# A change to a kernel

A Trainium2 kernel in Tile. Each change is traced through the code before it is run; then its result is given, and at the end why.

## The inputs

From the reference program:

~~~python
kernel_name = 'mk_decoder_postln_d1_seqx_r4_9ea57d'
~~~

The reference program's inputs, by name, type and shape:

~~~text
x: float32 [8, 256, 512]
ctx_2048: float32 [8, 256, 512]
mask_BxS2_ik0: int32 [8, 256]
L0_attn_W_Q: float32 [16, 512, 128]
L0_attn_W_K: float32 [16, 512, 128]
L0_attn_W_V: float32 [16, 512, 128]
L0_attn_W_O: float32 [16, 128, 512]
L0_attn_b_Q: float32 [16, 128]
L0_attn_b_K: float32 [16, 128]
L0_attn_b_V: float32 [16, 128]
L0_attn_b_O: float32 [512]
L0_xattn_Wq: float32 [512, 512]
L0_xattn_bq: float32 [512]
L0_xattn_Wk: float32 [512, 512]
L0_xattn_bk: float32 [512]
L0_xattn_Wv: float32 [512, 512]
L0_xattn_bv: float32 [512]
L0_xattn_Wo: float32 [512, 512]
L0_xattn_bo: float32 [512]
L0_xattn_ln_gamma: float32 [512]
L0_xattn_ln_beta: float32 [512]
L0_xattn_residual_scale: float32 []
L0_ffn_w1: float32 [2048, 512]
L0_ffn_b1: float32 [2048]
L0_ffn_gamma: float32 [2048]
L0_ffn_beta: float32 [2048]
L0_ffn_w2: float32 [512, 2048]
L0_ffn_b2: float32 [512]
~~~

## The kernel

This version passes the check below. Parts that the changes do not touch are left out, as marked.

~~~python
from bisect import insort
from contextlib import ExitStack
import math
import concourse.bass as bass
import concourse.tile as tile
from concourse import mybir
from concourse.masks import make_identity
from concourse._compat import with_exitstack
F32 = mybir.dt.float32
F32R = mybir.dt.float32r
BF16 = mybir.dt.bfloat16
F16 = mybir.dt.float16
I32 = mybir.dt.int32
AF = mybir.ActivationFunctionType
ALU = mybir.AluOpType
AX = mybir.AxisListType
B, S, D = 8, 256, 512
NH, DH = 16, 128
XH, XD = 16, 32
FF = 2048
NTOK = B * S
NT = NTOK // 128
NBP = 4
NHP = NH // 2
HP = 1024
MAGIC = 12582912.0
HALF = 1536.0
WARM = 14
MASKED = -1e30
EPS = 1e-5
E50 = math.exp(50.0)
EM50 = math.exp(-50.0)
PLAN = {
# ... lines 34 to 36 left out
    "off": {"c": {0: -8, 3: -8, 4: 26, 5: 10, 6: -12, 7: 5, 8: 5, 9: -3}, "f": {0: -6, 2: 8, 4: 7, 7: 4, 8: 8, 9: -9, 10: -12, 11: -1, 12: -14, 13:
# ... lines 38 to 44 left out
        -5}},
    "lim": {"wqraw": 1, "kvp": 2, "kvs": 4, "cr": 2, "woraw": 1, "x1T": 2, "tp": 3, "qst": 2, "qp": 4, "kx": 1, "vx": 1, "u": 2, "rr": 1, "den": 2,
        "pt": 2, "sc": 2, "av": 1, "rp": 2, "cT": 4, "d": 4, "xq": 2, "xT": 3, "xo": 1, "b1r": 1, "xx": 1, "h": 4, "hq": 3, "hT": 2, "y": 3, "up": 2,
        "dn": 3},
# ... lines 49 to 51 left out
SCHED = {
    "first": (
        "Q000 Q100 Q001 WK w00 u00 Q101 w10 u10 WV r00 R00 BA r10 Q010 Q011 w01 u01 H00 L00 Q110 R10 Q111 w11 u11 H10 L10 r01 V0 v0 V1 v1 "
        "X0 V2 v2 V3 v3 X1 R01 H01 L01 r11 R11 H11 L11 f0 f2 BW"
    ),
    "unit": (
        "Q000 s00 Q001 a00 s01 a01 w00 Q010 u00 S0 BA s10 r00 Q011 m0 o00- o01- a10 w01 d00- R00 X0 s11 r01 H00 x0 a11 "
        "o10- Q100 S1 Q101 u01 o11- w10 d01- L00 n0 m1 R01 r10 H01 BP N0 u10 R10 L01 x1 BK Q110 n1 Q111 w11 t00 d11- "
        "t01 V0 v0 BV H10 c01 k01 u11 r11 V1 v1 c00 V2 k00 N1 X1 f0 z00 G0 z01 y0 t10 t11 c10 R11 c11 V3 H11 l0 k10 k11 "
        "L10 L11 v2 z10 z11 G1 y1 d10- v3 BW f2 l1"
    ),
}
def f32(ap):
    return ap.bitcast(F32)
@with_exitstack
def decoder_kernel(ctx: ExitStack, tc: tile.TileContext, a, out):
    nc = tc.nc
    PSUM = bass.MemoryType.PSUM
    DRAM = bass.MemoryType.DRAM
    const = ctx.enter_context(tc.tile_pool(name="const", bufs=1))
    keep = ctx.enter_context(tc.tile_pool(name="keep", bufs=2))
    self_attn = ExitStack()
    sb = self_attn.enter_context(tc.tile_pool(name="sb", bufs=2))
    dram = ctx.enter_context(tc.tile_pool(name="dram", bufs=1, space=DRAM))
    pp = self_attn.enter_context(tc.tile_pool(name="pp", bufs=2, space=PSUM))
    BUFS = {"w": 5, "xt": 2, "raw": 3, "rf": 3, "rh": 3, "ve": 3, "vf": 3, "wf": 3, "sw": 3, "u": 4, "aw": 2, "e": 2, "sg": 2, "wt": 3, "z": 2,
            "bc": 3, "bv": 2, "sm": 8}
    PBUFS = {"pj": 3, "sc": 1, "wt": 2, "z": 1, "po": 1}
    mark, ends = [0], {}
    def in_order(names):
        ins = list(nc.cur_bb.bb.instructions)
        new = ins[mark[0]:]
        mark[0] = len(ins)
        for i in new:
            e = str(i.engine).split(".")[-1]
            if e in names:
                if e in ends:
                    tc.add_manual_dep(i, ends[e].name, mybir.DependencyInfo(mybir.DependencyClass.NoSync, mybir.DependencyReason.DATA), reason="order")
                ends[e] = i
    def T(tag, shape, dt=F32, name=None):
        return (keep if tag in ("w", "xt") else sb).tile(shape, dt, name=name or tag, tag=tag, bufs=BUFS.get(tag, 1))
    def PS(tag, shape):
        return pp.tile(shape, F32, name="p" + tag, tag="p" + tag, bufs=PBUFS[tag])
    ident = const.tile([128, 128], F32, name="ident")
    make_identity(nc, ident)
    ones = sb.tile([128, 128], F32, name="ones", tag="ones", bufs=1)
    nc.vector.memset(ones, 1.0)
    nhalf = const.tile([128, 1], F32, name="nhalf")
    nc.vector.memset(nhalf, -0.5)
    magic = const.tile([128, 1], F32, name="magic")
    nc.vector.memset(magic, MAGIC)
    acc = const.tile([128, NT, 512], F32, name="acc")
    half = const.tile([128, 1], F32, name="half")
    nc.vector.memset(half, HALF)
    unhalf = const.tile([128, 128], F16, name="unhalf")
    nc.vector.memset(unhalf, -HALF / 128)
    csum = const.tile([128, 512], F16, name="csum")
    wscale = const.tile([128, 4], F32, name="wscale")
    absum = sb.tile([128, 2, 8], F32, name="absum", tag="absum", bufs=1)
    a1s = const.tile([128, NT], F32, name="a1s")
    ctab = sb.tile([128, 1, 256], F32, name="ctab", tag="ctab", bufs=1)
    stab = sb.tile([128, 1, 256], F32, name="stab", tag="stab", bufs=1)
    bqk = sb.tile([128, 2, NH], F32, name="bqk", tag="bqk", bufs=1)
    bkx = const.tile([128, 4], F32, name="bkx")
    bqx = const.tile([128, 4], F32, name="bqx")
    rsc = const.tile([128, 3], F32, name="rsc")
    mki = sb.tile([128, B, 2], I32, name="mki", tag="mki", bufs=1)
    mkf = const.tile([128, B, 2], F32, name="mkf")
    xs = [dram.tile([128, 2, 4, 512], F32R, name=f"xs{i}") for i in range(NBP)]
    ks = [dram.tile([128, 4, 512], F32, name=f"ks{i}") for i in range(NBP)]
    vs = [dram.tile([128, 2, 512], F32, name=f"vs{b}") for b in range(B)]
    wq_s = [dram.tile([128, 8192], (BF16, F16)[i], name=f"wq{i}") for i in range(2)]
    def mm3(ps, lh, ll, rh, rl, first, last):
        nc.tensor.matmul(ps, lh, rh, start=first, stop=False)
        nc.tensor.matmul(ps, lh, rl, start=False, stop=False)
        nc.tensor.matmul(ps, ll, rh, start=False, stop=last)
    def raw_load(src):
        raw = T("raw", [128, 1024])
        nc.sync.dma_start(raw, src)
        return raw
    def split(hi, lo, raw, eng):
        nc.vector.tensor_copy(hi, raw)
        eng.tensor_tensor(lo, raw, f32(hi), ALU.subtract)
    def split_w(raw, tag="w"):
        w = T(tag, [128, 2, 1024], F32R)
        split(w[:, 0], w[:, 1], raw, nc.vector)
        return w
    def load_w(src):
        return split_w(raw_load(src))
    def x_raws(src):
        sf = src.rearrange("p k c -> p (k c)")
        return [raw_load(sf[:, 1024 * i : 1024 * i + 1024]) for i in range(2)]
    def x_split(t, raw, i, eng):
        tf = t.rearrange("p h k c -> p h (k c)")
        cs = slice(1024 * i, 1024 * i + 1024)
        split(tf[:, 0, cs], tf[:, 1, cs], raw, eng)
    def load_x(src, eng):
        raws = x_raws(src)
        t = T("xt", [128, 2, 4, 512], F32R)
        for i in range(2):
            x_split(t, raws[i], i, eng)
        return t
    def bcast(tag, name, n=512):
        t = T(tag, [128, n], name=name)
        nc.sync.dma_start(t, a[name].to_broadcast([128, n]))
        return t
    def wchunk(wi, c):
        return raw_load(a[f"w{wi + 1}T"][:, 1024 * c : 1024 * c + 1024])
    def wq_abs(raw, wi, c):
        nc.scalar.activation(raw, raw, AF.Abs, accum_out=absum[:, wi, c : c + 1])
    def wq_tot(wi):
        wq_t[wi] = T("sm", [128, 1], name="tot")
        nc.vector.tensor_reduce(wq_t[wi], absum[:, wi], AX.X, ALU.add)
    def wq_mean(wi):
        ps = PS("pj", [128, 512])
        nc.tensor.matmul(ps[:, 0:1], ones, wq_t[wi], start=True, stop=True)
        nc.vector.tensor_scalar(wscale[:, wi : wi + 1], ps[:, 0:1], 1.0 / (FF * D), 1e-5, ALU.mult, ALU.max)
        nc.vector.reciprocal(wscale[:, 2 + wi : 3 + wi], wscale[:, wi : wi + 1])
    def wq_round(raw, wi, c):
        nc.vector.tensor_scalar(raw, raw, wscale[:, 2 + wi : 3 + wi], 1.0, ALU.mult, ALU.min)
        nc.vector.tensor_scalar(raw, raw, -1.0, MAGIC, ALU.max, ALU.add)
        q = T("bc", [128, 1024], (BF16, F16)[wi], name="wqt")
        nc.vector.tensor_scalar(q, raw, -MAGIC, None, ALU.add)
        nc.sync.dma_start(wq_s[wi][:, 1024 * c : 1024 * c + 1024], q)
    wq_t = {}
    def setup_consts():
        nc.sync.dma_start(ctab[:, 0], a["ctab"])
        nc.sync.dma_start(stab[:, 0], a["stab"])
        nc.sync.dma_start(bqk, a["bqk"])
    def setup_late():
        nc.sync.dma_start(bkx, a["bkx"])
        nc.sync.dma_start(bqx, a["bqx"])
        nc.sync.dma_start(mki, a["maskT"])
        nc.sync.dma_start(rsc[:, 0:1], a["rs"].to_broadcast([128, 1]))
    def setup_late2():
        nc.vector.tensor_scalar(rsc[:, 0:1], rsc[:, 0:1], 0.0, 0.3, ALU.max, ALU.min)
        nc.vector.tensor_tensor(rsc[:, 1:2], rsc[:, 0:1], rsc[:, 0:1], ALU.mult)
        nc.vector.tensor_copy(mkf, mki)
        nc.vector.tensor_scalar(mkf, mkf, 0.5, E50, ALU.is_gt, ALU.mult)
        nc.vector.tensor_scalar(mkf, mkf, EM50, None, ALU.max)
    def init_acc(bp):
        ts_ = slice(4 * bp, 4 * bp + 4)
        nc.sync.dma_start(acc[:, ts_], a["xn"][:, ts_])
    hw, kv0 = {}, {}
    def load_hp(hp, n, raw=None):
        hw.setdefault(hp, {})[n] = split_w(raw_load(a[n][hp]) if raw is None else raw)
        if n == "wV":
            bvh = T("bv", [128, 256])
            nc.sync.dma_start(bvh, a["bV"][:, 256 * hp : 256 * hp + 256].to_broadcast([128, 256]))
            hw[hp]["bv"] = bvh
    def v3(t):
        return t.rearrange("p (b c) -> p b c", b=2)
    class Unit:
        def __init__(self, hp, bp):
            self.hp, self.bp = hp, bp
            self.r, self.at, self.ps, self.sw, self.u, self.v = {}, {}, {}, {}, {}, {}
        def load(self):
            self.xt = T("xt", [128, 2, 4, 512], F32R)
            nc.sync.dma_start(f32(self.xt[:]), f32(xs[self.bp][:]))
        def first(self, k, raw, wraw):
            if k == 0:
                self.xt = T("xt", [128, 2, 4, 512], F32R)
                hw.setdefault(0, {})["wQ"] = T("w", [128, 2, 1024], F32R)
            w = hw[0]["wQ"].rearrange("p h (k c) -> p h k c", k=4)[:, :, k]
            wr, xr = wraw[:, 256 * k : 256 * k + 256], raw[:, 512 * (k % 2) : 512 * (k % 2) + 512]
            nc.vector.tensor_copy(w[:, 0], wr)
            nc.scalar.copy(self.xt[:, 0, k], xr)
            nc.vector.tensor_tensor(w[:, 1], wr, f32(w[:, 0]), ALU.subtract)
            nc.vector.tensor_tensor(self.xt[:, 1, k], xr, f32(self.xt[:, 0, k]), ALU.subtract)
        def xload(self):
            self.raws = x_raws(a["xT"][self.bp])
        def xsplit(self, i):
            if i == 0:
                self.xt = T("xt", [128, 2, 4, 512], F32R)
            x_split(self.xt, self.raws[i], i, nc.vector)
        def qk(self, h, i, half):
            w = hw[self.hp]["wK" if i else "wQ"].rearrange("p h (k c) -> p h k c", k=4)
            xt = self.xt
            if half == 0:
                self.ps[h, i] = PS("pj", [128, 512])
            ps = self.ps[h, i]
            cs = slice(128 * h, 128 * h + 128)
            for k in (2 * half, 2 * half + 1):
                mm3(ps, w[:, 0, k, cs], w[:, 1, k, cs], xt[:, 0, k], xt[:, 1, k], k == 0, k == 3)
        def bias(self, h, i):
            return bqk[:, i, 2 * self.hp + h : 2 * self.hp + h + 1]
        def swap(self, h, i):
            ps, bias = self.ps[h, i], self.bias(h, i)
            sw = T("sw", [128, 512])
            self.sw[h, i] = sw
            nc.scalar.activation(sw[0:64], ps[64:128], AF.Identity, bias=bias[64:128])
            nc.scalar.activation(sw[64:128], ps[0:64], AF.Identity, bias=bias[0:64])
        def rcos(self, h, i):
            u = T("u", [128, 512])
            self.u[h, i] = u
            nc.vector.scalar_tensor_tensor(v3(u), v3(self.ps.pop((h, i))), self.bias(h, i), ctab.to_broadcast([128, 2, 256]), ALU.add, ALU.mult)
        def rsin(self, h, i):
            sw = self.sw[h, i]
            nc.gpsimd.tensor_tensor(v3(sw), v3(sw), stab.to_broadcast([128, 2, 256]), ALU.mult)
        def radd(self, h, i):
            u, sw = v3(self.u[h, i]), v3(self.sw.pop((h, i)))
            if i == 0:
                self.r[h] = T("rf", [128, 2, 256]), T("rh", [128, 1536], F32R)
                nc.gpsimd.tensor_tensor(v3(self.r[h][0][:, 0]), u[:, :, 0:128], sw[:, :, 0:128], ALU.add)
                u, sw = u[:, :, 128:256], sw[:, :, 128:256]
            nc.gpsimd.tensor_tensor(u, u, sw, ALU.add)
        def parts(self, h, i):
            c, n = ((0, 256), (512, 512))[i]
            r = self.r[h][1]
            return [v3(r[:, c + n * j : c + n * j + n]) for j in range(2)]
        def rhi(self, h, i):
            u = v3(self.u[h, i])
            nc.scalar.copy(self.parts(h, i)[0], u if i else u[:, :, 128:256])
        def rlo(self, h, i):
            u = v3(self.u.pop((h, i)))
            hi, lo = self.parts(h, i)
            if i:
                nc.vector.tensor_copy(v3(self.r[h][0][:, 1]), u[:, :, 0:128])
            (nc.gpsimd if i else nc.vector).tensor_tensor(lo, u if i else u[:, :, 128:256], f32(hi), ALU.subtract)
        def vp(self, t):
            wv = hw[self.hp]["wV"].rearrange("p h (k c) -> p h k c", k=4)
            self.ps["v", t] = PS("pj", [128, 512])
            ps = self.ps["v", t]
            ts_ = slice(128 * t, 128 * t + 128)
            for k in range(4):
                mm3(ps[:, 0:256], self.xt[:, 0, k, ts_], self.xt[:, 1, k, ts_], wv[:, 0, k], wv[:, 1, k], k == 0, k == 3)
        def vev(self, t):
            ps, bv = self.ps.pop(("v", t))[:, 0:256], hw[self.hp]["bv"]
            if t % 2:
                nc.vector.tensor_tensor(self.v[t // 2][1], ps, bv, ALU.add)
            else:
                self.v[t // 2] = T("ve", [128, 2, 256], F32R), T("vf", [128, 256])
                self.u["v", t] = T("u", [128, 256], name="vtmp")
                nc.vector.tensor_tensor(self.u["v", t], ps, bv, ALU.add)
        def vsp(self, t):
            v, vt = self.v[t // 2][0], self.u.pop(("v", t))
            nc.scalar.copy(v[:, 0], vt)
            nc.gpsimd.tensor_tensor(v[:, 1], vt, f32(v[:, 0]), ALU.subtract)
        def sc(self, b2, h):
            (qh, ql), (kh, kl) = self.parts(h, 0), self.parts(h, 1)
            q0, k0 = [v3(self.r[h][0][:, i]) for i in range(2)]
            sc = PS("sc", [128, 384])
            nc.tensor.matmul(sc[:, 0:128], q0[:, b2], k0[:, b2], start=True, stop=True)
            mm3(sc[:, 128:384], qh[:, b2], ql[:, b2], kh[:, b2], kl[:, b2], True, True)
            self.ps["s", b2, h] = sc
        def sev(self, b2, h):
            if h == 0:
                self.at[b2] = [T("aw", [128, 2, 3, 128]), T("sg", [128, 2, 3, 128], BF16)]
            aw, sg = self.at[b2]
            sc3 = self.ps.pop(("s", b2, h)).rearrange("p (a c) -> p a c", a=3)
            nc.scalar.activation(aw[:, h], sc3, AF.Abs, scale=1.0 / math.sqrt(DH))
            nc.scalar.activation(sg[:, h], sc3, AF.Sign)
        def sel(self, b2):
            aw = self.at[b2][0]
            for blk in (0, 2):
                nc.gpsimd.affine_select(aw[:, :, blk], aw[:, :, blk], pattern=[[0, 2], [-1, 128]],
                                        compare_op=ALU.is_ge, fill=MASKED, base=0, channel_multiplier=1)
        def smax(self, b2):
            aw, sg = self.at[b2]
            nm = T("sm", [128, 2, 2], name="nm")
            nc.vector.tensor_reduce(nm[:, :, 0], aw[:, :, 0], AX.X, ALU.max, negate=True)
            nc.vector.tensor_reduce(nm[:, :, 1], aw[:, :, 1:3].rearrange("p h a c -> p h (a c)"), AX.X, ALU.max, negate=True)
            self.at[b2] = [aw, sg, nm]
        def sexp(self, b2):
            aw, sg, nm = self.at[b2]
            rd = T("sm", [128, 2, 2], name="rd")
            for h in range(2):
                for i, blk in ((0, slice(0, 1)), (1, slice(1, 3))):
                    nc.scalar.activation(aw[:, h, blk], aw[:, h, blk], AF.Exp, bias=nm[:, h, i : i + 1], accum_out=rd[:, h, i : i + 1])
            self.at[b2] = [aw, sg, rd]
        def ssum(self, b2):
            rd = self.at[b2][2]
            nc.vector.tensor_scalar(rd, rd, 1e-6, None, ALU.add)
            nc.vector.reciprocal(rd, rd)
        def snorm(self, b2):
            aw, sg, rd = self.at[b2]
            e = T("e", [128, 2, 3, 128])
            for h in range(2):
                for i, blk in ((0, slice(0, 1)), (1, slice(1, 3))):
                    nc.vector.scalar_tensor_tensor(e[:, h, blk], aw[:, h, blk], rd[:, h, i : i + 1], sg[:, h, blk], ALU.mult, ALU.mult)
            self.at[b2] = [e, {}]
        def tr(self, b2, h):
            e, wt = self.at[b2]
            wps = PS("wt", [128, 3, 128])
            for i in range(3):
                nc.tensor.transpose(wps[:, i], e[:, h, i], ident)
            wt[h] = wps
        def tcp(self, b2, h):
            wt, wf = T("wt", [128, 4, 128], F32R), T("wf", [128, 128])
            d = self.at[b2][1]
            nc.scalar.copy(wt[:, 0:2], d[h][:, 0:2])
            nc.scalar.copy(wf, d[h][:, 2])
            d[h] = (d[h], wt, wf)
        def tlo(self, b2, h):
            d = self.at[b2][1]
            ps, wt, wf = d[h]
            nc.vector.tensor_tensor(wt[:, 2:4], ps[:, 0:2], f32(wt[:, 0:2]), ALU.subtract)
            d[h] = (wt, wf)
        def zv(self, b2, h):
            if h == 0:
                self.ps["z", b2] = PS("z", [128, 2, 256])
            zps = self.ps["z", b2]
            (wt, wf), (v, vf) = self.at[b2][1][h], self.v[b2]
            vh = slice(128 * h, 128 * h + 128)
            mm3(zps[:, h], v[:, 0, vh], v[:, 1, vh], wt[:, 0:2], wt[:, 2:4], True, False)
            nc.tensor.matmul(zps[:, h, 128:256], vf[:, vh], wf, start=False, stop=True)
        def zhi(self, b2):
            z = T("z", [128, 2, 2, 256], F32R)
            nc.scalar.copy(z[:, 0], self.ps["z", b2])
            self.at[b2] = [z]
        def zlo(self, b2):
            z = self.at[b2][0]
            nc.vector.tensor_tensor(z[:, 1], self.ps.pop(("z", b2)), f32(z[:, 0]), ALU.subtract)
        def op(self, b2, t):
            z = self.at[b2][0]
            wo = hw[self.hp]["wO"].rearrange("p h (k c) -> p h k c", k=2)
            ps = PS(("po", "z")[t], [128, 512])
            ts_ = slice(128 * t, 128 * t + 128)
            for h in range(2):
                mm3(ps, z[:, 0, h, ts_], z[:, 1, h, ts_], wo[:, 0, h], wo[:, 1, h], h == 0, h == 1)
            self.ps["o", b2, t] = ps
        def oacc(self, b2, t):
            tt = 4 * self.bp + 2 * b2 + t
            nc.vector.tensor_tensor(acc[:, tt], acc[:, tt], self.ps.pop(("o", b2, t)), ALU.add)
    def kpart(w, k):
        v = w[k // 2].rearrange("p h (k c) -> p h k c", k=2)
        return v[:, 0, k % 2], v[:, 1, k % 2]
    def kproj(ps, xt, wk, m):
        mc = slice(128 * m, 128 * m + 128)
        for k in range(4):
            wh, wl = kpart(wk, k)
            mm3(ps, wh[:, mc], wl[:, mc], xt[:, 0, k], xt[:, 1, k], k == 0, k == 3)
    def vproj(ps, xt, wv, t):
        ts_ = slice(128 * t, 128 * t + 128)
        for k in range(4):
            wh, wl = kpart(wv, k)
            mm3(ps, xt[:, 0, k, ts_], xt[:, 1, k, ts_], wh, wl, k == 0, k == 3)
    units = [Unit(hp, bp) for hp in range(NHP) for bp in range(NBP)]
    def run(fs):
        for f in fs:
            f()
    ATT = {"s": "sc", "a": "sev", "S": "sel", "m": "smax", "x": "sexp", "n": "ssum", "N": "snorm", "t": "tr", "c": "tcp", "k": "tlo",
           "z": "zv", "y": "zhi", "l": "zlo", "o": "op", "d": "oacc"}
    PRJ = {"w": "swap", "u": "rcos", "r": "rsin", "R": "radd", "H": "rhi", "L": "rlo", "f": "vsp", "Q": "qk", "V": "vp", "v": "vev"}
    def emit(spec, u, p, q, extra):
        for w in spec.split():
            if w[0] in PRJ:
                if u is not None:
                    getattr(u, PRJ[w[0]])(*[int(c) for c in w[1:]])
            elif w[0] in ATT:
                x = q if w[-1] == "-" else p
                if x is not None:
                    getattr(x, ATT[w[0]])(*[int(c) for c in w[1:].rstrip("-")])
            else:
                run(extra.get(w, []))
    bo = {}
    def add_bo(t):
        nc.gpsimd.tensor_tensor(acc[:, t], acc[:, t], bo["t"], ALU.add)
    A0 = 6
    def background(ui):
        u = units[ui]
        ex = {k: [] for k in ("BA", "BK", "BV", "BW", "X0", "X1", "G0", "G1", "BP", "WK", "WV")}
        if ui == 0:
            ex["WK"].append(lambda: load_hp(0, "wK", first["wK"]))
            ex["WV"].append(lambda: load_hp(0, "wV", first["wV"]))
        nx = units[ui + 1] if ui + 1 < len(units) else None
        if nx is not None and nx.hp == 0:
            ex["BA"].append(nx.xload)
            for i in range(2):
                ex[f"X{i}"].append(lambda i=i: nx.xsplit(i))
        elif nx is not None:
            ex["BA"].append(nx.load)
        if u.hp == 0:
            ex["BA" if ui else "X1"].append(lambda: init_acc(u.bp))
            ex["BA" if ui else "X1"].append(lambda: nc.sync.dma_start(f32(xs[u.bp][:]), f32(u.xt[:])))
        for n, hp, k0, k1 in ([("wO", u.hp, "BA", "BW")], [], [("wQ", u.hp + 1, "BA", "BW")],
                              [("wK", u.hp + 1, "BA", "BK"), ("wV", u.hp + 1, "BV", "BW")])[u.bp]:
            if (ui or n == "wO") and hp < NHP:
                raws = {}
                ex[k0].append(lambda n=n, hp=hp, raws=raws: raws.update(w=raw_load(a[n][hp])))
                ex[k1].append(lambda n=n, hp=hp, raws=raws: load_hp(hp, n, raws["w"]))
        for u0, per, f in ((A0, 2, wq_abs), (A0 + 10, 1, wq_round)):
            if u0 <= ui < u0 + 16 // per:
                for j in range(per):
                    i = per * (ui - u0) + j
                    rr = {}
                    ex["BA"].append(lambda i=i, rr=rr: rr.update(w=wchunk(i // 8, i % 8)))
                    ex[f"G{j}"].append(lambda i=i, rr=rr, f=f: f(rr["w"], i // 8, i % 8))
        if ui == 1:
            ex["BA"].append(lambda: bo.update(t=bcast("bc", "bO")))
        if ui == len(units) - 2:
            ex["BA"].append(lambda: kv0.update(wk0r=raw_load(a["wkx"][:, 0:1024])))
            ex["BW"].append(lambda: kv0.update(wk0=split_w(kv0["wk0r"])))
        if ui == len(units) - 1:
            ex["BA"].append(lambda: kv0.update(cr=x_raws(a["ctxT"][0]), wk1r=raw_load(a["wkx"][:, 1024:2048])))
            def ctx_split(i):
                if i == 0:
                    kv0["ctx"] = T("xt", [128, 2, 4, 512], F32R)
                x_split(kv0["ctx"], kv0["cr"][i], i, (nc.vector, nc.gpsimd)[i])
                kv0[f"wv{i}r"] = raw_load(a["wvx"][:, 1024 * i : 1024 * i + 1024])
            for i in range(2):
                ex[f"X{i}"].append(lambda i=i: ctx_split(i))
            for k, n in (("BK", "wk1"), ("BV", "wv0"), ("BW", "wv1")):
                ex[k].append(lambda n=n: kv0.update({n: split_w(kv0[n + "r"])}))
        if ui == 4:
            ex["BA"].append(setup_late)
        if ui == 5:
            ex["G0"].append(setup_late2)
        if ui in (A0 + 8, A0 + 9):
            ex["G0"] += [lambda wi=wi: (wq_tot, wq_mean)[ui - A0 - 8](wi) for wi in range(2)]
        if A0 + 2 <= ui < A0 + 18:
            ex["BP"].append(lambda: add_bo(ui - A0 - 2))
        return ex
    warm = PS("po", [128, 512])
    for i in range(WARM):
        nc.tensor.matmul(warm[:, 0:128], ones, ident, start=True, stop=True)
    nc.scalar.copy(T("sm", [128, 1]), nhalf)
    wraw, xraw = T("raw", [128, 1024]), [T("raw", [128, 1024]) for i in range(2)]
    x0 = a["xT"][0].rearrange("p k c -> p (k c)")
    for k in range(4):
        nc.sync.dma_start(wraw[:, 256 * k : 256 * k + 256], a["wQ"][0][:, 256 * k : 256 * k + 256])
        nc.sync.dma_start(xraw[k // 2][:, 512 * (k % 2) : 512 * (k % 2) + 512], x0[:, 512 * k : 512 * k + 512])
    setup_consts()
    first = {}
    for n in ("wK", "wV"):
        first[n] = T("z", [128, 1024])
        nc.sync.dma_start(first[n], a[n][0])
    for k in range(4):
        units[0].first(k, xraw[k // 2], wraw)
    for ui, u in enumerate(units):
        emit(SCHED["unit" if ui else "first"], u, units[ui - 1] if ui > 0 else None, units[ui - 2] if ui > 1 else None, background(ui))
        if ui == 0:
            in_order(["PE", "Activation", "DVE", "Pool", "SP"])
    prev, before = (units[-1], units[-2]) if units else (None, None)
    in_order(["Activation", "DVE", "Pool", "SP"])
    wk, wv, ctx0 = [kv0[f"wk{i}"] for i in range(2)], [kv0[f"wv{i}"] for i in range(2)], kv0["ctx"]
    bv0 = bcast("aw", "bvx")
    tail = ["s00 a00 o00- d00-", "s01 a01 S0 m0 o01- d01-", "s10 a10 x0 o10- d10- n0 N0", "s11 a11 S1 o11- d11-", "t00 t01 c00 c01 k00 k01 m1 x1",
            "z00 z01 y0 l0 n1 N1", "t10 t11 c10 c11 k10 k11", "z10 z11 y1 l1"]
    ctx1 = load_x(a["ctxT"][1], nc.gpsimd)
    for i in range(8):
        ps = PS("pj", [128, 512])
        st = T("rh", [128, 512], name="kv")
        if i < 4:
            kproj(ps, ctx0, wk, i)
            nc.scalar.activation(st, ps, AF.Identity, bias=bkx[:, i : i + 1])
            nc.sync.dma_start(ks[0][:, i], st)
        else:
            vproj(ps, ctx0, wv, i - 4)
            nc.vector.tensor_tensor(st, ps, bv0, ALU.add)
            nc.sync.dma_start(vs[(i - 4) // 2][:, i % 2], st)
        emit(tail[i], None, prev, before, {})
    emit("o00- d00- o01- d01- o10- d10- o11- d11-", None, None, prev, {})
    self_attn.close()
    in_order([])
    post = ctx.enter_context(tc.tile_pool(name="post", bufs=1))
    px = ctx.enter_context(tc.tile_pool(name="px", bufs=1, space=PSUM))
    CAP = {"w": 5, "xt": 2, "mv": 12, "D": 2, "B": 4, **PLAN["cap"]}
    LIM = {"sc": 2, "up": 2, "den": 1, "rr": 1, "wqraw": 1, "woraw": 1, "b1r": 1, "xT": 1, **PLAN["lim"]}
    kinds, maker, count = {}, {}, {}
    H, steps, tiles, unit, last, readers = {}, [], {}, [None], {}, {}
    class Step:
        pass
    def tile_(key, groups, shape, dt=F32):
        tiles[key] = [groups.split(), shape, dt, []]
        kinds.setdefault(key.rstrip("0123456789"), []).append(key)
    def S(opts, rd=(), wr=(), new=(), table=None):
        s = Step()
        s.start, s.table, s.label = None, table, (unit[0][0], count.setdefault(unit[0], 0))
        count[unit[0]] += 1
        s.i, s.opts, s.unit, s.new, s.deps, s.after = len(steps), opts, unit[0], list(new), set(), set()
        for k in rd:
            if k in last:
                s.deps.add(last[k])
            readers.setdefault(k, []).append(s)
        for k in wr:
            if k in last:
                s.deps.add(last[k])
            s.deps.update(readers.get(k, ()))
        for k in wr:
            last[k], readers[k] = s, []
        s.deps.discard(s)
        new = list(new)
        for k in {k.split("/")[0] for k in (*rd, *wr)}:
            if k in tiles:
                tiles[k][3].append(s)
                if k in new:
                    maker[k] = s
                elif k in maker:
                    s.after.add(maker[k])
        steps.append(s)
        return s
    def load(key, src, us=2.8, rd=(), part="", f=lambda t: t):
        S([("SP", us, lambda: nc.sync.dma_start(f(H[key]), src))], rd=rd, wr=[key + part], new=[] if key in made else [key])
        made.add(key)
    made = set()
    def mk(key, groups, shape, dt=F32):
        tile_(key, groups, shape, dt)
    def new(key):
        if key in made:
            return []
        made.add(key)
        return [key]
    def const_row(n, src):
        H[n] = post.tile([128, 512], F32, name=n, tag=n, bufs=1)
        S([("SP", 1.4, lambda: nc.sync.dma_start(H[n], a[src].to_broadcast([128, 512])))], rd=["kv:1"], wr=[n])
    def weight(n, i, src, groups):
        key, raw = f"{n}{i}", f"{n}raw{i}"
        mk(raw, "p4", [128, 1024])
        mk(key, groups, [128, 2, 1024], F32R)
        load(raw, a[src][:, 1024 * i : 1024 * i + 1024], rd=["kv:2"] if n == "wo" else [])
        S([("DVE+", 0.62, lambda: nc.vector.tensor_copy(H[key][:, 0], H[raw]))], rd=[raw], wr=[key + "/h"], new=new(key))
        S([(e, us, lambda g=g: g.tensor_tensor(H[key][:, 1], H[raw], f32(H[key][:, 0]), ALU.subtract))
           for e, us, g in (("DVE+", 1.2, nc.vector), ("POOL", 2.6, nc.gpsimd))], rd=[raw, key + "/h"], wr=[key + "/l"])
    def wkeys(n):
        return [f"{n}{i}/{p}" for i in range(2) for p in "hl"]
    def kp(n, k):
        v = H[f"{n}{k // 2}"].rearrange("p h (k c) -> p h k c", k=2)
        return v[:, 0, k % 2], v[:, 1, k % 2]
    def bank(key, groups="B D", shape=(128, 512), dt=F32):
        tile_(key, groups, list(shape), dt)
    def stats(src, mv):
        nc.vector.bn_stats(mv[:, 4:10], src)
        nc.vector.bn_aggr(mv[:, 0:2], mv[:, 4:10])
    def rstd(mv):
        nc.gpsimd.tensor_scalar(mv[:, 2:3], mv[:, 1:2], EPS, None, ALU.add)
        nc.gpsimd.tensor_tensor(mv[:, 3:4], mv[:, 2:3], nhalf, ALU.pow)
    def shift(mv):
        nc.vector.tensor_scalar(mv[:, 2:3], mv[:, 0:1], mv[:, 3:4], -1.0, ALU.mult, ALU.mult)
    def kv(bp):
        unit[0] = ("kv", bp)
        cx = f"ctx{bp}"
        if bp > 1:
            mk(cx, "xt", [128, 2, 4, 512], F32R)
            src = a["ctxT"][bp].rearrange("p k c -> p (k c)")
            for i in range(2):
                raw, cs = f"cr{bp}{i}", slice(1024 * i, 1024 * i + 1024)
                mk(raw, "p4", [128, 1024])
                load(raw, src[:, cs])
                def part(p, cs=cs):
                    return H[cx].rearrange("p h k c -> p h (k c)")[:, p, cs]
# ... lines 593 to 597 left out
        for i in range(8):
# ... lines 599 to 601 left out
            if i < 4:
                S([("PE", 2.8, lambda i=i, ps=ps: kproj(H[ps], H[cx], wk, i))], rd=ckeys + ["wk0", "wk1"], wr=[ps], new=[ps])
                S([("ACT", 0.58, lambda i=i, ps=ps, st=st: nc.scalar.activation(H[st], H[ps], AF.Identity, bias=bkx[:, i : i + 1]))],
                  rd=[ps], wr=[st] + ([f"kv:{i}"] if bp == 1 else []), new=[st])
                S([("SP", 1.4, lambda i=i, st=st: nc.sync.dma_start(ks[bp][:, i], H[st]))], rd=[st], wr=[f"ks{bp}:{i}"])
            else:
                t = i - 4
                S([("PE", 2.8, lambda t=t, ps=ps: vproj(H[ps], H[cx], wv, t))], rd=ckeys + ["wv0", "wv1"], wr=[ps], new=[ps])
                S([("DVE", 0.62, lambda ps=ps, st=st: nc.vector.tensor_tensor(H[st], H[ps], H["bvb"], ALU.add))],
                  rd=[ps, "bvb"], wr=[st], new=[st])
                S([("SP", 1.4, lambda t=t, st=st: nc.sync.dma_start(vs[2 * bp + t // 2][:, t % 2], H[st]))], rd=[st], wr=[f"vs{2 * bp + t // 2}:{t % 2}"])
    def q(b):
        unit[0] = ("q", b)
# ... lines 615 to 627 left out
            def tps(tt=tt, ps=ps):
                for k in range(4):
                    nc.tensor.transpose(H[ps][:, k], acc[:, tt, 128 * k : 128 * k + 128], ident)
# ... lines 631 to 639 left out
            def proj(m=m, ps=ps):
                mc = slice(128 * m, 128 * m + 128)
                for k in range(4):
                    wh, wl = kp("wq", k)
                    mm3(H[ps], wh[:, mc], wl[:, mc], H[x1][:, 0, k], H[x1][:, 1, k], k == 0, k == 3)
# ... lines 645 to 652 left out
    def x(b):
        unit[0] = ("x", b)
        bp, b2 = b // 2, b % 2
        qx, kx, vx, u, den, rr, rs = [f"{n}{b}" for n in ("qst", "kx", "vx", "u", "den", "rr", "rs")]
        mk(kx, "p4", [128, 4, 256])
        mk(vx, "p4", [128, 2, 512])
        mk(u, "p4 p8", [128, 4, 256])
        mk(rr, "p2", [128, 256])
        mk(rs, "p2", [128, 256], F32R)
        load(kx, ks[bp][:, :, 256 * b2 : 256 * b2 + 256], rd=["kv:2"] + [f"ks{bp}:{m}" for m in range(4)])
        load(vx, vs[b][:], rd=["kv:2"] + [f"vs{b}:{t}" for t in range(2)])
        bank(den, "B", [128, 256])
        for m in range(4):
# ... lines 666 to 672 left out
            def score(m=m, sc=sc):
                for kt in range(2):
                    for j in range(4):
                        p_ = slice(32 * j, 32 * j + 32)
                        nc.tensor.matmul(H[sc[j // 2]][:, j % 2, kt], H[kx][p_, m, 128 * kt : 128 * kt + 128], H[qx][p_, m], start=True, stop=True)
# ... lines 678 to 682 left out
            for kt in range(2):
                S([("DVE+", 0.68, lambda pt=pt, kt=kt: nc.vector.tensor_scalar(H[pt][:, kt], H[pt][:, kt], EM50, mkf[:, b, kt : kt + 1], ALU.max, ALU.min))],
                  rd=[f"{pt}/0", f"{pt}/1"], wr=[f"{pt}/c{kt}"])
            def avs(m=m, pt=pt, av=av):
                for kt in range(2):
                    for j in range(4):
                        h = 4 * m + j
                        nc.tensor.matmul(H[av][32 * j : 32 * j + 32, m % 2], H[vx][:, kt, 32 * h : 32 * h + 32], H[pt][:, kt, j], start=kt == 0, stop=kt == 1)
                for kt in range(2):
                    for j in range(4):
                        nc.tensor.matmul(H[den][32 * j : 32 * j + 32], H["esel"][:, m], H[pt][:, kt, j], start=m == 0 and kt == 0, stop=m == 3 and kt == 1)
            S([("PE", 1.95, avs)], rd=[f"{pt}/c0", f"{pt}/c1", vx, "esel"], wr=[f"{av}/{m % 2}", f"{den}"] + ([f"{u}/0"] if m == 1 else []),
              new=new(av) + new(den) + (new(u) if m == 1 else []))
            if m % 2:
                g = m // 2
                S([("ACT", 0.49, lambda g=g, av=av: nc.scalar.copy(H[u][:, 2 * g : 2 * g + 2], H[av])),
                   ("DVE", 0.61, lambda g=g, av=av: nc.vector.tensor_copy(H[u][:, 2 * g : 2 * g + 2], H[av]))],
                  rd=[f"{av}/0", f"{av}/1"], wr=[f"{u}/{g}"])
        S([("ACT", 0.33, lambda: nc.scalar.activation(H[rr], H[den], AF.Identity, scale=1.0 + 1e-8))], rd=[den], wr=[rr], new=[rr])
        S([("DVE", 1.7, lambda: nc.vector.reciprocal(H[rr], H[rr]))], wr=[rr])
        S([("DVE+", 0.3, lambda: nc.vector.tensor_copy(H[rs], H[rr])), ("ACT", 0.4, lambda: nc.scalar.copy(H[rs], H[rr]))], rd=[rr], wr=[rs], new=[rs])
        S([("DVE+", 0.4, lambda: nc.vector.scalar_tensor_tensor(H[rs], f32(H[rs]), H["lorow"], H[rr], ALU.mult, ALU.add))], rd=[rr, "lorow"], wr=[rs])
        for g in range(2):
            rp = f"rp{b}{g}"
            bank(rp, "B D", [128, 2, 256])
            def spread(g=g, rp=rp):
                for c in range(2):
                    nc.tensor.matmul(H[rp][:, c], H["rsel"][:, 2 * g + c], H[rs], start=True, stop=True)
# ... lines 711 to 713 left out
        for qi in range(2):
# ... lines 715 to 724 left out
            def uq(qi=qi):
                return H[u][:, :, 128 * qi : 128 * qi + 128]
# ... lines 727 to 730 left out
            def oproj(cT=cT, ps=ps):
                for k in range(4):
                    wh, wl = kp("wo", k)
                    mm3(H[ps], H[cT][:, 0, k], H[cT][:, 1, k], wh, wl, k == 0, False)
                nc.tensor.matmul(H[ps], H["one"], H["bo"], start=False, stop=True)
            S([("PE", 3.3, oproj)], rd=[f"{cT}/h", f"{cT}/l", "one", "bo"] + wkeys("wo"), wr=[ps], new=[ps])
            S([("DVE", 0.8, lambda ps=ps, m1=m1: stats(H[ps], H[m1]))], rd=[ps], wr=[m1], new=[m1])
            def scale1(m1=m1):
                mv = H[m1]
                nc.gpsimd.tensor_scalar(mv[:, 2:3], mv[:, 1:2], rsc[:, 1:2], EPS, ALU.mult, ALU.add)
                nc.gpsimd.tensor_tensor(mv[:, 3:4], mv[:, 2:3], nhalf, ALU.pow)
                nc.gpsimd.tensor_tensor(mv[:, 3:4], mv[:, 3:4], rsc[:, 0:1], ALU.mult)
# ... lines 743 to 752 left out
            def absmax(tt=tt, m2=m2):
                s = H[m2]
                nc.vector.tensor_reduce(s[:, 10:11], acc[:, tt], AX.X, ALU.max, apply_absolute_value=True)
                nc.vector.tensor_scalar(s[:, 10:11], s[:, 10:11], EPS, 1.0 / 127.0, ALU.max, ALU.mult)
                nc.vector.reciprocal(s[:, 11:12], s[:, 10:11])
            S([("DVE", 0.85, absmax)], rd=[A], wr=[f"{m2}/s"])
            def inverse(tt=tt, m2=m2, xq=xq):
                s, xq = H[m2], H[xq]
                nc.gpsimd.tensor_tensor(a1s[:, tt : tt + 1], s[:, 10:11], wscale[:, 0:1], ALU.mult)
                nc.gpsimd.memset(xq[:, 512:640], 0.0)
                inv = s[:, 12:13]
                nc.gpsimd.tensor_tensor(inv, s[:, 11:12], wscale[:, 2:3], ALU.mult)
                for n in (3, 2, 1):
                    c0 = 512 + 33 * (3 - n)
                    nc.gpsimd.tensor_copy(xq[:, c0 : c0 + 32 * n - 31 : 32], inv.to_broadcast([128, n]))
                    if n > 1:
                        nc.gpsimd.tensor_tensor(inv, inv, xq[:, c0 : c0 + 1], ALU.subtract)
# ... lines 770 to 772 left out
            S([(e, us, lambda tt=tt, g=g: g.tensor_tensor(acc[:, tt], acc[:, tt], H["b2b"], ALU.add))
               for e, us, g in (("POOL", 1.3, nc.gpsimd), ("DVE+", 0.65, nc.vector))], rd=["b2b"], wr=[A])
            S([("DVE+", 0.36, lambda d=d, xq=xq: nc.vector.tensor_scalar(H[xq][:, 0:512], H[d], MAGIC + 127.0, -MAGIC, ALU.min, ALU.add))],
              rd=[d], wr=[f"{xq}/q"], new=new(xq))
            S([("SP", 1.6, lambda xq=xq, xT=xT: nc.sync.dma_start_transpose(H[xT], H[xq]))], rd=[f"{xq}/i", f"{xq}/q"], wr=[xT, "dmat"], new=[xT])
            S([("SP", 0.9, lambda tt=tt, xT=xT: nc.sync.dma_start(xqs[tt], H[xT]))], rd=[xT], wr=[f"xqs{tt}"])
    def ffn_tables():
        unit[0] = ("w", 0)
        for wi in range(2):
            key = f"fw{wi}"
            mk(key, "xt", [128, 8192], (BF16, F16)[wi])
            for c in range(4):
                cs = slice(2048 * c, 2048 * c + 2048)
                load(key, wq_s[wi][:, cs], 2.8, rd=["ks3:0"], part=f"/{c}", f=lambda t, cs=cs: t[:, cs])
        for n in ("g2", "be2"):
            mk(n, "w", [128, 2048])
# ... lines 789 to 794 left out
            def rows(r=r, cs=cs):
                t, b1s = H[r], H["b1s"]
                for n in (96, 64, 32):
                    nc.vector.tensor_copy(b1s[0:n, cs], t[0:n])
                    if n > 32:
                        nc.vector.tensor_tensor(t[0 : n - 32], t[0 : n - 32], b1s[0 : n - 32, cs], ALU.subtract)
            S([("DVE+", 2.5, rows)], wr=[r, f"b1s/{c}"], new=new("b1s"))
        bank("csp")
        mk("cone", "p2", [128, 128], F16)
        S([("POOL", 0.3, lambda: nc.gpsimd.memset(H["cone"], 1.0))], wr=["cone"], new=new("cone"))
        def sums():
            for k in range(16):
                nc.tensor.matmul(H["csp"], H["cone"], H["fw1"][:, 512 * k : 512 * k + 512], start=k == 0, stop=k == 15)
        S([("PE", 3.6, sums)], rd=["cone"] + [f"fw1/{c}" for c in range(4)], wr=["csp"], new=["csp"])
        S([("DVE", 0.6, lambda: nc.vector.tensor_copy(csum, H["csp"]))], rd=["csp"], wr=["csum"])
    def ffn(tt):
        unit[0] = ("f", tt)
        x2, h, st, hq, hT, dn, y, my = [f"{n}{tt}" for n in ("xx", "h", "fs", "hq", "hT", "dn", "y", "my")]
        mk(x2, "p2", [128, 5, 128], BF16)
        mk(h, "w p8" if tt >= PLAN["hx"] else "w", [128, 2048])
        mk(st, "mv", [128, 16])
        mk(hq, "p4 w", [128, 2048], F16)
        mk(hT, "p4 w", [128, 16, 128], F16)
        mk(y, "p2", [128, 512])
        mk(my, "mv", [128, 16])
# ... lines 820 to 823 left out
            def up(g=g, ps=ps):
                for c in range(2):
                    o = H[ps][:, 512 * c : 512 * c + 512]
                    f0 = 1024 * g + 512 * c
                    for k in range(4):
                        nc.tensor.matmul(o, H[x2][:, k], H["fw0"][:, 2048 * k + f0 : 2048 * k + f0 + 512], start=k == 0, stop=False)
                    nc.tensor.matmul(o, H[x2][0:96, 4], H["b1s"][:, f0 : f0 + 512], start=False, stop=True)
# ... lines 831 to 835 left out
        def mean():
            nc.vector.tensor_scalar(H[st][:, 2:4], H[st][:, 0:2], -1.0 / FF, 0.0, ALU.mult, ALU.add, accum_out=H[st][:, 4:5])
# ... lines 838 to 841 left out
        def spread():
            s = H[st]
            nc.gpsimd.tensor_scalar(s[:, 5:6], s[:, 5:6], 1.0 / FF, EPS, ALU.mult, ALU.add)
            nc.gpsimd.tensor_tensor(s[:, 6:7], s[:, 5:6], nhalf, ALU.pow)
            nc.gpsimd.tensor_tensor(s[:, 7:8], s[:, 4:5], s[:, 6:7], ALU.mult)
# ... lines 847 to 850 left out
        if tt in PLAN["dve"]:
            S([("DVE+", 1.22, lambda: nc.vector.scalar_tensor_tensor(H[h][:, lo], H[h][:, lo], H[st][:, 4:5], H["g2"][:, lo], ALU.add, ALU.mult))],
              rd=[f"{st}/m", "g2", hq], wr=[hh[0]])
            S([("DVE+", 1.25, lambda: nc.vector.scalar_tensor_tensor(H[h][:, lo], H[h][:, lo], H[st][:, 6:7], H["be2"][:, lo], ALU.mult, ALU.add))],
              rd=[f"{st}/q", "be2"], wr=[hh[0]])
        else:
            S([("ACT", 1.15, lambda: nc.scalar.activation(H[h][:, lo], H[h][:, lo], AF.Identity, bias=H[st][:, 7:8], scale=H[st][:, 6:7]))],
              rd=[f"{st}/q"], wr=[hh[0]])
# ... lines 859 to 865 left out
        def scale():
            s = H[st]
            nc.vector.tensor_tensor(s[:, 8:9], s[:, 8:9], s[:, 9:10], ALU.max)
            nc.vector.tensor_scalar(s[:, 8:9], s[:, 8:9], EPS, 1.0 / 127.0, ALU.max, ALU.mult)
            nc.vector.reciprocal(s[:, 9:10], s[:, 8:9])
# ... lines 871 to 878 left out
        def down(ks_):
            for k in ks_:
                nc.tensor.matmul(H[dn], H[hT][:, k], H["fw1"][:, 512 * k : 512 * k + 512], start=k == 0, stop=False)
            if 15 in ks_:
                nc.tensor.matmul(H[dn], unhalf, csum, start=False, stop=True)
# ... lines 884 to 890 left out
                def turn(c=c, tr=tr):
                    for k in range(8):
                        nc.tensor.transpose(H[tr][:, k], H[hq][:, 1024 * c + 128 * k : 1024 * c + 128 * k + 128], H[f"idn{tt}"])
# ... lines 894 to 907 left out
    xqs = [dram.tile([128, 5, 128], BF16, name=f"xqs{t}") for t in range(NT)]
# ... lines 909 to 925 left out
    for n, shape, dt in (("bo", [128, 512], F32R), ("one", [128, 128], F32R), ("esel", [128, 4, 32], F32), ("rsel", [128, 4, 128], F32R)):
        H[n] = post.tile(shape, dt, name=n, tag=n, bufs=1)
    mk("bor", "p2", [128, 512])
    load("bor", a["box"].to_broadcast([128, 512]), 1.4, rd=["kv:1"])
    def bo_split():
        nc.vector.tensor_copy(H["bo"], H["bor"])
        nc.vector.tensor_tensor(H["bo"][32:64], H["bor"][32:64], f32(H["bo"][32:64]), ALU.subtract)
    S([("DVE+", 1.2, bo_split)], rd=["bor"], wr=["bo"])
    mk("onez", "p2", [128, 128])
    def one_make():
        z = H["onez"]
        nc.gpsimd.memset(z, 0.0)
        nc.gpsimd.memset(z[0:1], 1.0)
        nc.gpsimd.memset(z[32:33], 1.0)
    S([("POOL", 0.6, one_make)], wr=["onez"], new=new("onez"))
    S([("DVE", 0.2, lambda: nc.vector.tensor_copy(H["one"], H["onez"]))], rd=["onez"], wr=["one"])
    def esel_make():
        nc.gpsimd.memset(H["esel"], 0.0)
        for m in range(4):
            nc.gpsimd.memset(H["esel"][:, m, 8 * m : 8 * m + 8], 1.0)
    S([("POOL", 0.8, esel_make)], wr=["esel"])
    H["lorow"] = rsc[:, 2:3]
    def rsel_make():
        for m in range(4):
            first, second = [ident[:, 8 * m + i : 128 : 32].rearrange("p (j o) -> p j o", o=1).to_broadcast([128, 4, 32]) for i in range(2)]
            nc.vector.tensor_tensor(H["rsel"][:, m].rearrange("p (j d) -> p j d", d=32), first, second, ALU.add)
        nc.vector.tensor_reduce(H["lorow"], ident[:, 0:128:8], AX.X, ALU.add)
        nc.vector.tensor_scalar(H["lorow"], H["lorow"], -1.0, None, ALU.add)
# ... lines 954 to 972 left out
    LAG = {"PE": 0.22, "ACT": 0.16, "DVE": 0.14, "POOL": 0.12, "SP": 0.1}
    ISSUE, LATENCY, SWITCH = 0.4, 2.0, 1.3
# ... lines 975 to 994 left out
    def places(s):
        got, n, alive, where = dict(avail), {}, {}, {}
        for k in s.new:
            d = kind[k]
            g = next((g for g in tiles[k][0] if got[g] > 0), None)
            if g is None or kinds[d][made_of[d] + n.get(d, 0)] != k or live[d] + n.get(d, 0) >= LIM.get(d, 99):
                return None
            got[g] -= 1
            n[d] = n.get(d, 0) + 1
            where[k] = g
        return where
# ... lines 1006 to 1072 left out
    for s in done:
        for k in s.new:
            g = place[k]
            p = px if g in ("D", "B") else keep if g in ("w", "xt") else post
            H[k] = p.tile(tiles[k][1], tiles[k][2], name=k, tag=g, bufs=CAP[g])
        s.fn()
    in_order(["PE", "Activation", "DVE", "Pool", "SP"])
def kernel(**inputs):
# ... lines 1081 to 1085 left out
    def colsT(x):
        return x.reshape(NBP, 512, 4, 128).transpose(0, 3, 2, 1)
    perm = np.concatenate([np.arange(0, DH, 2), np.arange(1, DH, 2)])
    def whead(w):
        return w.reshape(NHP, 2, 4, 128, DH).transpose(0, 3, 2, 1, 4).reshape(NHP, 128, 1024)
    def wlin(w):
        n = w.shape[0]
        return w.T.reshape(-1, 128, n).transpose(1, 0, 2).reshape(128, -1)
# ... lines 1094 to 1133 left out
    aps = {k: nc.dram_tensor(k, v.shape, mybir.dt.from_np(v.dtype), kind="ExternalInput").ap() for k, v in arrays.items()}
    out = nc.dram_tensor("out_0_dram", (NT, 128, 512), F32, kind="ExternalOutput").ap()
# ... lines 1136 to 1140 left out
~~~

## The check

Each version is built for the chip and then run in the instruction-level simulator with its race detector on. The run must end, and the outputs must be finite and agree with the reference within bounds. A version can fail by a data race, a semaphore race, a deadlock, NaN or inf, wrong values, a read of memory that it has not written, or a refusal by the build. The simulator fills memory that was never written with NaN and refuses most reads of bytes that still belong to an earlier tile. Tile gives a tile its slot at its first write; tiles of one tag take their slots in the order in which the code first writes them, while other ready work may be reordered; a deadlock over slots is found when the kernel is built.

## Change 1, to the kernel above

~~~diff
--- before.py
+++ after.py
@@ -167,12 +167,15 @@
         nc.tensor.matmul(ps[:, 0:1], ones, wq_t[wi], start=True, stop=True)
         nc.vector.tensor_scalar(wscale[:, wi : wi + 1], ps[:, 0:1], 1.0 / (FF * D), 1e-5, ALU.mult, ALU.max)
         nc.vector.reciprocal(wscale[:, 2 + wi : 3 + wi], wscale[:, wi : wi + 1])
-    def wq_round(raw, wi, c):
-        nc.vector.tensor_scalar(raw, raw, wscale[:, 2 + wi : 3 + wi], 1.0, ALU.mult, ALU.min)
-        nc.vector.tensor_scalar(raw, raw, -1.0, MAGIC, ALU.max, ALU.add)
-        q = T("bc", [128, 1024], (BF16, F16)[wi], name="wqt")
-        nc.vector.tensor_scalar(q, raw, -MAGIC, None, ALU.add)
-        nc.sync.dma_start(wq_s[wi][:, 1024 * c : 1024 * c + 1024], q)
+    def wq_round(raw, wi, c, step):
+        if step == 0:
+            nc.vector.tensor_scalar(raw, raw, wscale[:, 2 + wi : 3 + wi], 1.0, ALU.mult, ALU.min)
+        elif step == 1:
+            nc.vector.tensor_scalar(raw, raw, -1.0, MAGIC, ALU.max, ALU.add)
+        else:
+            q = T("bc", [128, 1024], (BF16, F16)[wi], name="wqt")
+            nc.vector.tensor_scalar(q, raw, -MAGIC, None, ALU.add)
+            nc.sync.dma_start(wq_s[wi][:, 1024 * c : 1024 * c + 1024], q)
     wq_t = {}
     def setup_consts():
         nc.sync.dma_start(ctab[:, 0], a["ctab"])
@@ -430,29 +433,32 @@
                 raws = {}
                 ex[k0].append(lambda n=n, hp=hp, raws=raws: raws.update(w=raw_load(a[n][hp])))
                 ex[k1].append(lambda n=n, hp=hp, raws=raws: load_hp(hp, n, raws["w"]))
-        for u0, per, f in ((A0, 2, wq_abs), (A0 + 10, 1, wq_round)):
-            if u0 <= ui < u0 + 16 // per:
-                for j in range(per):
-                    i = per * (ui - u0) + j
-                    rr = {}
-                    ex["BA"].append(lambda i=i, rr=rr: rr.update(w=wchunk(i // 8, i % 8)))
-                    ex[f"G{j}"].append(lambda i=i, rr=rr, f=f: f(rr["w"], i // 8, i % 8))
+        if A0 <= ui < A0 + 8:
+            for j in range(2):
+                i = 2 * (ui - A0) + j
+                rr = {}
+                ex["BA"].append(lambda i=i, rr=rr: rr.update(w=wchunk(i // 8, i % 8)))
+                ex[f"G{j}"].append(lambda i=i, rr=rr: wq_abs(rr["w"], i // 8, i % 8))
+        if A0 + 10 <= ui < A0 + 26:
+            ci, cr = ui - A0 - 10, {}
+            ex["BA"].append(lambda: cr.update(w=wchunk(ci // 8, ci % 8)))
+            for step, k in enumerate(("G0", "G1", "BW")):
+                ex[k].append(lambda step=step: wq_round(cr["w"], ci // 8, ci % 8, step))
         if ui == 1:
             ex["BA"].append(lambda: bo.update(t=bcast("bc", "bO")))
         if ui == len(units) - 2:
             ex["BA"].append(lambda: kv0.update(wk0r=raw_load(a["wkx"][:, 0:1024])))
             ex["BW"].append(lambda: kv0.update(wk0=split_w(kv0["wk0r"])))
         if ui == len(units) - 1:
-            ex["BA"].append(lambda: kv0.update(cr=x_raws(a["ctxT"][0]), wk1r=raw_load(a["wkx"][:, 1024:2048])))
+            ex["BA"].append(lambda: kv0.update(cr=x_raws(a["ctxT"][0])))
             def ctx_split(i):
                 if i == 0:
                     kv0["ctx"] = T("xt", [128, 2, 4, 512], F32R)
                 x_split(kv0["ctx"], kv0["cr"][i], i, (nc.vector, nc.gpsimd)[i])
-                kv0[f"wv{i}r"] = raw_load(a["wvx"][:, 1024 * i : 1024 * i + 1024])
             for i in range(2):
                 ex[f"X{i}"].append(lambda i=i: ctx_split(i))
-            for k, n in (("BK", "wk1"), ("BV", "wv0"), ("BW", "wv1")):
-                ex[k].append(lambda n=n: kv0.update({n: split_w(kv0[n + "r"])}))
+            ex["X0"].append(lambda: kv0.update(wk1r=raw_load(a["wkx"][:, 1024:2048])))
+            ex["BW"].append(lambda: kv0.update(wk1=split_w(kv0["wk1r"])))
         if ui == 4:
             ex["BA"].append(setup_late)
         if ui == 5:
@@ -484,7 +490,8 @@
             in_order(["PE", "Activation", "DVE", "Pool", "SP"])
     prev, before = (units[-1], units[-2]) if units else (None, None)
     in_order(["Activation", "DVE", "Pool", "SP"])
-    wk, wv, ctx0 = [kv0[f"wk{i}"] for i in range(2)], [kv0[f"wv{i}"] for i in range(2)], kv0["ctx"]
+    wk, ctx0 = [kv0[f"wk{i}"] for i in range(2)], kv0["ctx"]
+    wv = [load_w(a["wvx"][:, 1024 * i : 1024 * i + 1024]) for i in range(2)]
     bv0 = bcast("aw", "bvx")
     tail = ["s00 a00 o00- d00-", "s01 a01 S0 m0 o01- d01-", "s10 a10 x0 o10- d10- n0 N0", "s11 a11 S1 o11- d11-", "t00 t01 c00 c01 k00 k01 m1 x1",
             "z00 z01 y0 l0 n1 N1", "t10 t11 c10 c11 k10 k11", "z10 z11 y1 l1"]
~~~

### Trace

1. The diff, hunk by hunk.
   - `wq_round` takes a `step`. Steps 0 and 1 work in place on a `raw` tile. Step 2 makes the `bc` tile `q` and stores it into `wq_s`.
   - `background`: the shared loop becomes two blocks. `wq_abs` stays at `G0`/`G1` for ui 6..13. For ui 16..31 the chunk is loaded at `BA` and its steps go to `G0`, `G1` and `BW`.
   - ui 31: besides the chunk, `BA` loads only the two context halves. `wk1r` moves to `X0` and the `wk1` split to `BW`. The `wv` loads and splits leave this unit.
   - After the unit loop: `wv` comes from two `load_w` calls, using tags `raw` (3) and `w` (5).

2. Are the three steps complete and in order? The "unit" string has `G0` after `z00`, `G1` after `z11` and `BW` after `v3`, so steps 0, 1, 2 are emitted in that order. All three are VectorE instructions on one tile. Tile tracks the read-after-write through `raw`, and `in_order([... "DVE" ...])` keeps code order on that engine. The arithmetic is the same: scale and min, max and add MAGIC, then subtract MAGIC. "first" has no `G0`, but ui 0 registers none of this. Values hold.

3. Do the lambdas capture the right objects? `ci` and `cr` are locals of one `background(ui)` call, made anew per unit and never rebound inside it. `step` is bound by default argument. At ui 31 the key `"cr"` of `kv0` is a dictionary key, distinct from the local `cr`. For ui 16, ci = 0 gives `wchunk(0, 0)`. For ui 24, ci = 8 gives `wchunk(1, 0)`. For ui 31, ci = 15 gives `wchunk(1, 7)`. All sixteen chunks of `wq_s[0]` and `wq_s[1]` are still written, 1024 columns each.

4. Is `wscale[:, 2 + wi]` written before step 0? `wq_tot` runs at ui 14 and `wq_mean` at ui 15, both at `G0`. Step 0 first runs at ui 16. The `wq_abs` range 6..13 with i = 0..15 equals the old one, so `absum` is full by then.

5. Can the longer-lived chunk exhaust `raw` (3 slots)? With `in_order` holding SP, DVE, Activation and Pool to code order, a late release could block.
   - ui 16 (bp 0): `BA` takes the wO raw and the chunk, two live; both end at `BW`.
   - ui 18 (bp 2): wQ raw and chunk, two live.
   - ui 19 (bp 3): wK raw and chunk at `BA`; `BK` frees wK; `BV` takes the wV raw, so two are live; `BW` ends them.
   - ui 30: chunk 14 and `wk0r`, two live. `BW` runs step 2 and then the `wk0` split.
   - ui 31: chunk 15, then the two context halves, three live. `X0` runs `ctx_split(0)` first, since it was appended first, which frees a slot, and then loads `wk1r`: three live. `X1` frees the second half. `BW` ends chunk 15 and then `wk1r`.
   Every allocation in code order finds a free slot, so no wait depends on later code. The former code put four `raw` loads in that `BA`; the new demand is lower.

6. Does the `bc` tag suffer? `q` is made at `BW`, one per unit, and stored at once. `bo["t"]` holds one of the three slots through ui 23. At most two are held in code order. Both tile forms are 2 KiB per partition.

7. Does the `w` tag (5) hold?
   - At ui 30 `BW`: wQ, wK, wV and wO of hp 7 are four, and `wk0` is the fifth. The wO of hp 6 has its last reader in `o11-` of unit 27, emitted at ui 29, so it is free.
   - At ui 31 `BW`: `Q111` and `V3` are already emitted, so wQ, wK and wV of hp 7 have no later readers. Live are wO, `wk0` and `wk1`.
   - After the loop: wO, `wk0`, `wk1`, `wv0`, `wv1` make five.
   It fits exactly, and nothing else takes `w` until the later phase. That final set of live tiles is the one the former code also reached.

8. After the loop, could `raw` or the tail form a slot cycle? The order is wv0 raw, wv1 raw, then the two raws of `ctx1`. The fourth waits for the wv0 split, which needs only its own load and a `w` slot freed by matmuls of ui 31. `bv0` takes an `aw` slot until the four `vproj` evictions. Those need wv, `ctx0`, a `pj` bank and an `rh` slot. The wv loads depend on none of the tail's attention work, so moving them adds no edge back from `aw`. In the tail, while `bv0` holds the other slot, `a10` needs the `aw` slot that `N0` frees; `N0` needs `x0`, which is emitted after `a10` on the same engine. Is ACT bound to code order there? The next call is `in_order([])`, which adds no chains, so `x0` may go first.

9. Is every read of `wv` after its write? `vproj(ps, ctx0, wv, i - 4)` starts at i = 4, after both `load_w` calls, and Tile orders the matmuls behind the splits. `kproj` uses `wk`, whose `wk1` was put in `kv0` at ui 31 `BW`, before the list is built. `kpart` reads `w[k // 2]` as `[128, 2, 1024]` F32R, the shape that `split_w` makes. Later, `kv(bp)` uses the same Python names `wk` and `wv`. A leftover lookup of `kv0["wv0"]` would raise an error; the printed lines have none. Lines 593 to 597, 599 to 601 and 909 to 925 are not printed, so how the later planner registers these keys cannot be read.

10. Operand rules: the moved instructions are unchanged in engine, dtype and memory. No PSUM bank is touched anew. The split in `load_w` runs VectorE on SBUF tiles that all start at partition 0, so the Trainium skill's hazard of two SBUF inputs starting in different quadrants does not arise.

11. Is the stored table ordered before its reader? Chunk 15 reaches `wq_s[1]` from ui 31 `BW`, a little later than before. The reader in `ffn_tables` loads `wq_s[wi][:, cs]` in the last phase. Both are accesses to a Tile DRAM tile, so the semaphore wait is generated from the overlap.

12. Weighing: no fault was found on the printed lines. The riskiest new access is the pair of `wv` tiles made after the loop with all five `w` slots filled. It closes because `Q111` and `V3` are emitted before them, leaving wO, `wk0` and `wk1` as the only other live tiles. The forecast is that the version passes, with the unprinted planner lines as the remaining doubt.

Verdict before the run: it passes the check (chance of passing: 88 in 100).

### Result

The version passed the check.

## Why change 1 passed

A near version produced NaN or inf:

~~~text
NonfiniteError: wq1_114 has 131072 nan elements, 50%
~~~

From that version to this one:

~~~diff
--- before.py
+++ after.py
@@ -441,8 +441,8 @@
                 ex[f"G{j}"].append(lambda i=i, rr=rr: wq_abs(rr["w"], i // 8, i % 8))
         if A0 + 10 <= ui < A0 + 26:
-            i, rr = ui - A0 - 10, {}
-            ex["BA"].append(lambda: rr.update(w=wchunk(i // 8, i % 8)))
+            ci, cr = ui - A0 - 10, {}
+            ex["BA"].append(lambda: cr.update(w=wchunk(ci // 8, ci % 8)))
             for step, k in enumerate(("G0", "G1", "BW")):
-                ex[k].append(lambda step=step: wq_round(rr["w"], i // 8, i % 8, step))
+                ex[k].append(lambda step=step: wq_round(cr["w"], ci // 8, ci % 8, step))
         if ui == 1:
             ex["BA"].append(lambda: bo.update(t=bcast("bc", "bO")))
~~~

The place most easily broken is late binding in `background`. Its lambdas run from `emit`, after `background(ui)` has returned, so an unbound name has its last value there. At ui 31 the context block runs `for i in range(2)` in the same function and leaves `i` at 1. The passing version uses `ci, cr = ui - A0 - 10, {}`, and nothing in `background` rebinds those, so chunk 15 goes to `wchunk(1, 7)` and to `wq_s[1]`, columns 7168 to 8191.

The near version had `i, rr = ui - A0 - 10, {}`. At ui 31 its `i` was 15 when set and 1 when the lambdas ran, so chunk 1 of the first table was loaded, rounded and stored again, and chunk 7 of `wq_s[1]` was never written. The message fits: 131072 is 128 × 1024, one chunk, and half of the 128 × 2048 slice that `ffn_tables` loads with `load(key, wq_s[wi][:, cs], ...)`. For ui 16 to 30 the context loop does not run, so `i` keeps its value.

The rule is Python's closure binding, read from the code; the simulator's NaN fill made the hole visible. The moves of `raw` and `w` loads are the other risk; counting slots in code order finds none short.

On a chip. No chip run of this version is shown, and a pass in the simulator leaves that open.

The trace in hindsight. Step 3 decided it: "locals of one `background(ui)` call, made anew per unit and never rebound inside it" is the fact the near version lacked, and its check of ci = 15 giving `wchunk(1, 7)` is the chunk that went missing there. It did not name the `for i in range(2)` loop at ui 31. Recounted: four former `raw` loads in `BA` at ui 31, five `w` tiles after the loop, `bo["t"]` read through ui 23, the order `G0`, `G1`, `BW`. Step 12 called the `wv` pair riskiest; the near run points at step 3 instead. Step 9 rested partly on left-out lines; the pass settles its doubt about the later planner and the slot doubts of steps 5 to 8.

To carry over. When deferred lambdas are given plain captured names in place of bound defaults, list every later assignment to those names in the enclosing function, loop variables included, and check the trips on which they run.
